# A change to a kernel

A Trainium2 kernel in Tile. Each change is traced through the code before it is run; then its result is given, and at the end why.

## The reference

~~~python
import numpy as np
import jax
import jax.numpy as jnp
def _softmax(x, axis=-1):
    return jax.nn.softmax(x, axis=axis)
def _gelu(x):
    return jax.nn.gelu(x, approximate=True)
def _silu(x):
    return jax.nn.silu(x)
def _sigmoid(x):
    return jax.nn.sigmoid(x)
def _layernorm(x, axis=-1, eps=1e-05):
    m = jnp.mean(x, axis=axis, keepdims=True)
    v = jnp.var(x, axis=axis, keepdims=True)
    return (x - m) / jnp.sqrt(v + eps)
def _scatter_add(tgt, idx, src, axis=0):
    return tgt.at[idx].add(src)
def _segment_sum(src, seg, n):
    return jax.ops.segment_sum(src, seg, n)
kernel_name = 'mk_sandwich_d1_jaxref_r2_a9e720'
def setup_inputs(seed: int=0):
    np.random.seed(seed)
    _w = jnp.asarray
    def _L0_attn_setup():
        import jax, jax.numpy as jnp
        import numpy as np
        H = 16
        W = 128
        NEG = -1000000000.0
        key = jax.random.key(seed)
        k1, k2 = jax.random.split(key)
        x = jax.random.normal(k1, (4, 2048, 512), dtype=jnp.float32)
        w_qkv = jax.random.normal(k2, (512, 1536), dtype=jnp.float32) * 0.02
        return {'x': x, 'w_qkv': w_qkv}
    _L0_attn_in = _L0_attn_setup()
    def _L0_ffn_setup():
        import jax, jax.numpy as jnp
        import numpy as np
        B, S, H, F, E = (8, 1024, 512, 2048, 8)
        INIT_LAMBDA = 0.2
        key = jax.random.key(seed)
        ks = jax.random.split(key, 12)
        std = 0.02
        return {'hidden_states': jax.random.normal(ks[0], (B, S, H), jnp.float32), 'gate_w1': jax.random.normal(ks[1], (H, H), jnp.float32) * 0.01, 'gate_b1': jnp.zeros((H,), jnp.float32), 'gate_w2': jax.random.normal(ks[2], (E, H), jnp.float32) * 0.01, 'gate_b2': jnp.full((E,), INIT_LAMBDA, jnp.float32), 'W1': jax.random.normal(ks[3], (F, H), jnp.float32) * std, 'b1': jax.random.normal(ks[4], (F,), jnp.float32) * std, 'W2': jax.random.normal(ks[5], (H, F), jnp.float32) * std, 'b2': jax.random.normal(ks[6], (H,), jnp.float32) * std, 'TW1': jax.random.normal(ks[7], (E, F, H), jnp.float32) * std, 'Tb1': jax.random.normal(ks[8], (E, F), jnp.float32) * std, 'TW2': jax.random.normal(ks[9], (E, H, F), jnp.float32) * std, 'Tb2': jax.random.normal(ks[10], (E, H), jnp.float32) * std}
    _L0_ffn_in = _L0_ffn_setup()
    _d = {'L0_attn_x': _L0_attn_in['x'], 'L0_attn_w_qkv': _L0_attn_in['w_qkv'], 'L0_ffn_gate_w1': _L0_ffn_in['gate_w1'], 'L0_ffn_gate_b1': _L0_ffn_in['gate_b1'], 'L0_ffn_gate_w2': _L0_ffn_in['gate_w2'], 'L0_ffn_gate_b2': _L0_ffn_in['gate_b2'], 'L0_ffn_W1': _L0_ffn_in['W1'], 'L0_ffn_b1': _L0_ffn_in['b1'], 'L0_ffn_W2': _L0_ffn_in['W2'], 'L0_ffn_b2': _L0_ffn_in['b2'], 'L0_ffn_TW1': _L0_ffn_in['TW1'], 'L0_ffn_Tb1': _L0_ffn_in['Tb1'], 'L0_ffn_TW2': _L0_ffn_in['TW2'], 'L0_ffn_Tb2': _L0_ffn_in['Tb2']}
    _x0 = _d['L0_attn_x']
    _d['L0_attn_x'] = jax.random.normal(jax.random.fold_in(jax.random.key(seed), 1), (4, 2048, 512), dtype=_x0.dtype)
    del _x0
    return _d
def reference(L0_attn_x, L0_attn_w_qkv, L0_ffn_gate_w1, L0_ffn_gate_b1, L0_ffn_gate_w2, L0_ffn_gate_b2, L0_ffn_W1, L0_ffn_b1, L0_ffn_W2, L0_ffn_b2, L0_ffn_TW1, L0_ffn_Tb1, L0_ffn_TW2, L0_ffn_Tb2):
    def _L0_attn_ref(x, w_qkv):
        import jax, jax.numpy as jnp
        import numpy as np
        H = 16
        W = 128
        NEG = -1000000000.0
        B, L, D = x.shape
        E = D // H
        nw = L // W
        qkv = x @ w_qkv
        q, k, v = jnp.split(qkv, 3, axis=-1)
        def to_win(t):
            return t.reshape(B, L, H, E).transpose(0, 2, 1, 3).reshape(B, H, nw, W, E)
        q, k, v = map(to_win, (q, k, v))
        pad = lambda t: jnp.pad(t, ((0, 0), (0, 0), (1, 1), (0, 0), (0, 0)))
        kp, vp = (pad(k), pad(v))
        k_ctx = jnp.concatenate([kp[:, :, i:i + nw] for i in range(3)], axis=3)
        v_ctx = jnp.concatenate([vp[:, :, i:i + nw] for i in range(3)], axis=3)
        scale = E ** (-0.5)
        scores = jnp.einsum('bhnqe,bhnke->bhnqk', q * scale, k_ctx)
        key_pos = (jnp.arange(nw)[:, None] - 1) * W + jnp.arange(3 * W)[None, :]
        valid = (key_pos >= 0) & (key_pos < L)
        scores = jnp.where(valid[None, None, :, None, :], scores, NEG)
        attn = jax.nn.softmax(scores, axis=-1)
        out = jnp.einsum('bhnqk,bhnke->bhnqe', attn, v_ctx)
        return out.reshape(B, H, L, E).transpose(0, 2, 1, 3).reshape(B, L, D)
    def _L0_ffn_ref(hidden_states, gate_w1, gate_b1, gate_w2, gate_b2, W1, b1, W2, b2, TW1, Tb1, TW2, Tb2):
        import jax, jax.numpy as jnp
        import numpy as np
        B, S, H, F, E = (8, 1024, 512, 2048, 8)
        INIT_LAMBDA = 0.2
        x = hidden_states
        h = jax.nn.relu(jnp.einsum('bsh,oh->bso', x, gate_w1) + gate_b1)
        g = jnp.einsum('bso,eo->bse', h, gate_w2) + gate_b2
        g = g.mean(axis=1)
        mW1 = W1 + jnp.einsum('be,efh->bfh', g, TW1)
        mb1 = b1 + g @ Tb1
        mW2 = W2 + jnp.einsum('be,ehf->bhf', g, TW2)
        mb2 = b2 + g @ Tb2
        u = jax.nn.gelu(jnp.einsum('bsh,bfh->bsf', x, mW1) + mb1[:, None, :])
        out = jnp.einsum('bsf,bhf->bsh', u, mW2) + mb2[:, None, :]
        return out
    x = L0_attn_x
    x = x + _layernorm(_L0_attn_ref(_layernorm(x, axis=-1), L0_attn_w_qkv), axis=-1)
    x = x + _layernorm(_L0_ffn_ref(_layernorm(x, axis=-1), L0_ffn_gate_w1, L0_ffn_gate_b1, L0_ffn_gate_w2, L0_ffn_gate_b2, L0_ffn_W1, L0_ffn_b1, L0_ffn_W2, L0_ffn_b2, L0_ffn_TW1, L0_ffn_Tb1, L0_ffn_TW2, L0_ffn_Tb2), axis=-1)
    return x
_drawn_inputs = setup_inputs
def setup_inputs(seed=0):
    import zlib
    import numpy as np
    out = dict(_drawn_inputs(seed))
    spreads = {'L0_ffn_gate_b1': (0.0, 0.737), 'L0_ffn_gate_b2': (0.20000000298023224, 0.2)}
    factors = {'L0_ffn_gate_w1': 3.548, 'L0_ffn_Tb1': 4.153, 'L0_ffn_Tb2': 2.72}
    for name, (base, spread) in spreads.items():
        noise = np.random.default_rng([zlib.crc32(name.encode()), seed]).standard_normal(out[name].shape)
        drawn = base * np.exp(spread * noise) if base else spread * noise
        out[name] = jnp.asarray(drawn.astype(out[name].dtype))
    for name, factor in factors.items():
        out[name] = (out[name] * factor).astype(out[name].dtype)
    return out
~~~

## The kernel

This version passes the check below.

~~~python
from contextlib import ExitStack
import concourse.bass as bass
import concourse.tile as tile
from concourse import mybir
from concourse.bass import ts
from concourse.masks import make_identity
from concourse._compat import with_exitstack
F32 = mybir.dt.float32
AF = mybir.ActivationFunctionType
ALU = mybir.AluOpType
AX = mybir.AxisListType
PSUM = bass.MemoryType.PSUM
DRAM = bass.MemoryType.DRAM
P = 128
NB, L, D = 4, 2048, 512
H, E = 16, 32
W = 128
NW = L // W
KC = D // P
TB = 512
WB = TB // W
NBLK = L // TB
FF = 2048
NX = 8
FC = FF // P
HX = NX // 2
EPS = 1e-5
QSCALE = float(E) ** -0.5
@with_exitstack
def sandwich(ctx: ExitStack, tc: tile.TileContext, x, w_qkv, gw1, gb1, gw2, gb2, w1, b1, w2, b2, tw1, tb1, tw2, tb2, out):
    nc = tc.nc
    ctx.enter_context(tc.manual_schedule())
    const = ctx.enter_context(tc.tile_pool(name="const", bufs=1))
    small = ctx.enter_context(tc.tile_pool(name="small", bufs=4))
    mix = ctx.enter_context(tc.tile_pool(name="mix", bufs=2))
    wp = ctx.enter_context(tc.tile_pool(name="wp", bufs=1))
    dram = ctx.enter_context(tc.tile_pool(name="dram", bufs=1, space=DRAM))
    NBK = NB * NBLK
    NWA = NB * NW
    NS = NWA * KC
    HC = FC // 2
    Q = D // 2
    ident = const.tile([P, P], F32, name="ident")
    ones = const.tile([1, P], F32, name="ones")
    mhalf = const.tile([P, 1], F32, name="mhalf")
    g_all = [const.tile([P, NX], F32, name=f"g{b}") for b in range(NB)]
    mb1_all = [const.tile([P, FC], F32, name=f"mb1_{b}") for b in range(NB)]
    gw1_sb = const.tile([P, KC, D], F32, name="gw1_sb")
    gw2_sb = const.tile([P, KC, NX], F32, name="gw2_sb")
    gb1_sb = const.tile([P, KC], F32, name="gb1_sb")
    gb2_row = const.tile([P, NX], F32, name="gb2_row")
    gb2_col = const.tile([NX, 1], F32, name="gb2_col")
    b1_sb = const.tile([P, FC], F32, name="b1_sb")
    tb1_sb = const.tile([P, NX, FC], F32, name="tb1_sb")
    b2_sb = const.tile([1, D], F32, name="b2_sb")
    tb2_sb = const.tile([NX, D], F32, name="tb2_sb")
    x1_d = {W_: dram.tile([P, D], F32, name=f"x1d_{W_}") for W_ in range(NWA)}
    xT_d = {K: dram.tile([P, KC, TB], F32, name=f"xTd_{K}") for K in range(NBK)}
    m1_d = {
        (b, c, i): dram.tile([P, 2, n, Q], F32, name=f"m1d_{b}_{c}_{i}")
        for b in range(NB)
        for c in range(0, HC, 2)
        for i, n in enumerate((4, 3))
    }
    m2_d = {b: dram.tile([P, 7, HC, Q], F32, name=f"m2d_{b}") for b in range(NB)}
    mb2_d = {b: dram.tile([P, D], F32, name=f"mb2d_{b}") for b in range(NB)}
    A11, A12, S1, S2, S4, S3, A22 = range(7)
    def stats(src, tag):
        st = small.tile([P, 6], F32, tag="st", name=f"st_{tag}")
        nc.vector.bn_stats(st, src)
        mv = small.tile([P, 2], F32, tag="mv", name=f"mv_{tag}")
        nc.vector.bn_aggr(mv, st)
        ve = small.tile([P, 1], F32, tag="ve", name=f"ve_{tag}")
        nc.gpsimd.tensor_scalar(ve, mv[:, 1:2], EPS, None, ALU.add)
        rs = small.tile([P, 1], F32, tag="rs", name=f"rs_{tag}")
        nc.gpsimd.tensor_tensor(rs, ve, mhalf, ALU.pow)
        return mv, rs
    def normalize(dst, src, sm):
        mv, rs = sm
        nc.vector.tensor_scalar(dst, src, mv[:, 0:1], rs, ALU.subtract, ALU.mult)
    def mixer():
        todo = [(b, s, c, e) for b in range(NB) for s in range(2) for c in range(HC) for e in range(NX)]
        ets, accs = {}, {}
        late = []
        def halves(t):
            return t.rearrange("(h c) p d -> c p h d", h=2)
        def load(n):
            b, s, c, e = todo[n]
            base, exps = ((w1, tw1), (w2, tw2))[s]
            if e == 0:
                acc = mix.tile([P, 2, D], F32, tag="acc", name=f"acc_{b}_{s}_{c}")
                nc.sync.dma_start(acc, halves(base)[c])
                accs[b, s, c] = acc
            et = mix.tile([P, 2, D], F32, tag="exps", bufs=4, name=f"exps_{b}_{s}_{c}_{e}")
            nc.sync.dma_start(et, halves(exps[e])[c])
            ets[n] = et
        def store(b, s, c, acc, sums):
            rows = acc.rearrange("p h (q d) -> p h q d", d=Q)
            if s == 0:
                early, later = (m1_d[b, c - c % 2, i][:, c % 2] for i in range(2))
                nc.sync.dma_start(early[:, A11 : A12 + 1, :], rows[:, 0])
                nc.sync.dma_start(early[:, S1 : S2 + 1, :], sums[:, 0:2, :])
                nc.sync.dma_start(later[:, S4 - 4, :], sums[:, 2, :])
                nc.sync.dma_start(later[:, S3 - 4 : A22 - 3, :], rows[:, 1])
            else:
                nc.sync.dma_start(m2_d[b][:, A11 : A12 + 1, c, :], rows[:, :, 0, :])
                nc.sync.dma_start(m2_d[b][:, S1 : S4 + 1, c, :], sums)
                nc.sync.dma_start(m2_d[b][:, S3 : A22 + 1, c, :], rows[:, :, 1, :])
        for n in range(3):
            load(n)
        for n, (b, s, c, e) in enumerate(todo):
            if n + 3 < len(todo):
                load(n + 3)
            for f in late:
                f()
            late = []
            acc = accs[b, s, c]
            nc.vector.scalar_tensor_tensor(acc, ets.pop(n), g_all[b][:, e : e + 1], acc, ALU.mult, ALU.add)
            yield
            if e == NX - 1:
                del accs[b, s, c]
                q = [[acc[:, h, j * Q : (j + 1) * Q] for j in range(2)] for h in range(2)]
                a11, a12, a21, a22 = (q[i][j] if s == 0 else q[j][i] for i in range(2) for j in range(2))
                sums = mix.tile([P, 3, Q], F32, tag="sums", bufs=1, name=f"sums_{b}_{s}_{c}")
                nc.vector.tensor_tensor(sums[:, 0, :], a21, a22, ALU.add)
                nc.vector.tensor_tensor(a21, a11, a21, ALU.subtract)
                nc.vector.tensor_tensor(sums[:, 1, :], sums[:, 0, :], a11, ALU.subtract)
                nc.vector.tensor_tensor(sums[:, 2, :], a12, sums[:, 1, :], ALU.subtract)
                late.append(lambda b=b, s=s, c=c, acc=acc, sums=sums: store(b, s, c, acc, sums))
                yield
        for f in late:
            f()
    def gate_matmuls(pm, xT, oc, kcs=range(KC)):
        for kc in kcs:
            nc.tensor.matmul(pm, lhsT=gw1_sb[:, kc, ts(oc, P)], rhs=xT[:, kc, :], start=(kc == 0), stop=(kc == KC - 1))
    def gate_sum(pm, K, oc, hsum, spare):
        hr = spare(f"hr_{K}_{oc}")
        k = K % NBLK
        nc.scalar.activation(hr, pm, AF.Relu, bias=gb1_sb[:, oc : oc + 1], accum_out=hsum[:, oc, k : k + 1])
    def gate_half(pm, xT, ocs, kcs):
        for n, oc in enumerate(ocs):
            for kc in kcs[n]:
                nc.tensor.matmul(
                    pm[:, n * Q : (n + 1) * Q],
                    lhsT=gw1_sb[:, kc, ts(oc, P)],
                    rhs=xT[:, kc, :],
                    start=(n == kc == 0),
                    stop=True,
                    skip_group_check=True,
                )
    def gate_half_sum(pm, ocs, col, spare):
        hr = spare(f"hrl_{ocs[0]}_{col}")
        for n, oc in enumerate(ocs):
            part = slice(n * Q, (n + 1) * Q)
            nc.scalar.activation(
                hr[:, part],
                pm[:, part],
                AF.Relu,
                bias=gb1_sb[:, oc : oc + 1],
                accum_out=hsum_of[NB - 1][:, oc, col : col + 1],
            )
    def gate_end(b, hsum, spare, bank):
        hm = small.tile([P, KC], F32, tag="hm", name=f"hm_{b}")
        gc = small.tile([NX, 1], F32, tag="gc", name=f"gc_{b}")
        hbs = []
        gcb = small.tile([NX, P], F32, tag="gcb", bufs=1, name=f"gcb_{b}")
        def means():
            nc.vector.tensor_reduce(hm, hsum, AX.X, ALU.add)
            nc.vector.tensor_scalar(hm, hm, 1.0 / L, None, ALU.mult)
            hb = spare(f"hb_{b}").rearrange("p (k t) -> p k t", t=P)
            nc.vector.tensor_copy(hb, hm.unsqueeze(2).to_broadcast([P, KC, P]))
            hbs.append(hb)
        def experts():
            pg = bank(f"pg_{b}")
            for kc in range(KC):
                nc.tensor.matmul(pg[:, :NX], lhsT=hbs[0][:, kc, :], rhs=gw2_sb[:, kc, :], start=(kc == 0), stop=(kc == KC - 1))
            for kc in range(KC):
                nc.tensor.matmul(
                    pg[:NX, NX : NX + 1],
                    lhsT=gw2_sb[:, kc, :],
                    rhs=hm[:, kc : kc + 1],
                    start=(kc == 0),
                    stop=(kc == KC - 1),
                )
            nc.vector.tensor_tensor(gc, pg[:NX, NX : NX + 1], gb2_col, ALU.add)
            nc.vector.tensor_tensor(g_all[b], pg[:, :NX], gb2_row, ALU.add)
            nc.vector.tensor_copy(gcb, gc.to_broadcast([NX, P]))
            mb1 = mb1_all[b]
            for e in range(NX):
                nc.vector.scalar_tensor_tensor(
                    mb1, tb1_sb[:, e, :], g_all[b][:, e : e + 1], b1_sb if e == 0 else mb1, ALU.mult, ALU.add
                )
        def biases():
            pb = bank(f"pb_{b}")
            nc.tensor.matmul(pb, lhsT=gcb, rhs=tb2_sb, start=True, stop=False)
            nc.tensor.matmul(pb, lhsT=ones, rhs=b2_sb, start=False, stop=True)
            mb2 = spare(f"mb2s_{b}")
            nc.vector.tensor_copy(mb2, pb)
            nc.sync.dma_start(mb2_d[b], mb2)
        return means, experts, biases
    win = {}
    oT_last = const.tile([P, KC, P], F32, name="oT_last")
    hsum_of = {
        b: const.tile([P, KC, NBLK + (b == NB - 1)], F32, name=f"hsum_{b}") for b in range(NB)
    }
    def out_transposes(W_, pt):
        for g in range(KC):
            nc.tensor.transpose(pt[:, g, :], win[W_]["oT"][:, g, :], ident)
    def out_scaled(W_, pt):
        st = win[W_]
        rden = small.tile([P, H], F32, tag="rden", name=f"rden_{W_}")
        nc.vector.reciprocal(rden, st["den"])
        a = st["a"]
        nc.vector.tensor_tensor(
            a.rearrange("p (h e) -> p h e", e=E),
            pt.rearrange("p g (r e) -> p (g r) e", e=E),
            rden.unsqueeze(2).to_broadcast([P, H, E]),
            ALU.mult,
        )
        st["sb"] = stats(a, f"b{W_}")
    def residual(W_):
        st = win[W_]
        x1 = st["x1"]
        normalize(x1, st["a"], st["sb"])
        nc.vector.tensor_tensor(x1, x1, st["x"], ALU.add)
        nc.sync.dma_start(x1_d[W_], x1)
        st["sc"] = stats(x1, f"c{W_}")
    def normed(W_):
        st = win[W_]
        normalize(st["xn2"], st["x1"], st["sc"])
    def xn2_transposes(W_, pt):
        for kc in range(KC):
            nc.tensor.transpose(pt[:, kc, :], win[W_]["xn2"][:, ts(kc, P)], ident)
    def xn2_store(W_, pt):
        K, w = divmod(W_, WB)
        xo = win[W_]["xo"]
        nc.scalar.copy(xo, pt)
        nc.sync.dma_start(xT_d[K][:, :, ts(w, P)], xo)
        del win[W_]
    xT_of, tT_of, w1_of = {}, {}, {}
    def load_block(K):
        xT_of[K] = wp.tile([P, KC, TB], F32, tag="w0", name=f"fxT_{K}")
        nc.sync.dma_start(xT_of[K], xT_d[K])
    def quarters(K):
        xT = xT_of[K]
        return [xT[:, 2 * i : 2 * i + 2, j * Q : (j + 1) * Q] for i in range(2) for j in range(2)]
    def right_sums(K):
        b11, b12, b21, b22 = quarters(K)
        t = tT_of[K] = wp.tile([P, 4, 2, Q], F32, tag="w1", name=f"tT_{K}")
        nc.vector.tensor_tensor(t[:, 0], b12, b11, ALU.subtract)
        nc.vector.tensor_tensor(t[:, 2], b22, b12, ALU.subtract)
        nc.vector.tensor_tensor(t[:, 1], b22, t[:, 0], ALU.subtract)
        nc.vector.tensor_tensor(t[:, 3], b21, t[:, 1], ALU.subtract)
    def load_first(b, c, i, pool, tag):
        w1_of[c, i] = pool.tile([P, 2, (4, 3)[i], Q], F32, tag=tag, name=f"w1_{c}_{i}_{b}")
        nc.sync.dma_start(w1_of[c, i], m1_d[b, c, i])
    blend = mixer()
    with ExitStack() as actx:
        qkvp = actx.enter_context(tc.tile_pool(name="qkvp", bufs=2))
        work = actx.enter_context(tc.tile_pool(name="work", bufs=2))
        wp2 = actx.enter_context(tc.tile_pool(name="wp2", bufs=1))
        ps_s = actx.enter_context(tc.tile_pool(name="ps_s", bufs=2, space=PSUM))
        ps_t = actx.enter_context(tc.tile_pool(name="ps_t", bufs=2, space=PSUM))
        ps_o = actx.enter_context(tc.tile_pool(name="ps_o", bufs=1, space=PSUM))
        ps_m = actx.enter_context(tc.tile_pool(name="ps_m", bufs=1, space=PSUM))
        def load_tile(K, t, tag, bufs):
            b, k = divmod(K, NBLK)
            xt = qkvp.tile([P, D], F32, tag=tag, bufs=bufs, name=f"{tag}_{K}_{t}")
            nc.sync.dma_start(xt, x[b, k * TB + t * P : k * TB + (t + 1) * P])
            return xt
        x_of, xs_of, xn_of, xnT_of, q_of, k_of, v_of, gT_of = {}, {}, {}, {}, {}, {}, {}, {}
        for t in range(WB):
            x_of[0, t] = load_tile(0, t, "x", 4)
        wqkv = [wp.tile([P, KC, D], F32, tag=f"w{i}", name=f"wqkv_{i}") for i in range(3)]
        for i in range(3):
            nc.sync.dma_start(wqkv[i], w_qkv[:, ts(i, D)].rearrange("(k p) o -> p k o", p=P))
        make_identity(nc, ident)
        nc.gpsimd.memset(ones, 1.0)
        nc.gpsimd.memset(mhalf, -0.5)
        def load_rest():
            nc.sync.dma_start(gw1_sb, gw1.rearrange("(k p) o -> p k o", p=P))
            nc.sync.dma_start(gw2_sb, gw2.rearrange("(k p) e -> p k e", p=P))
            nc.sync.dma_start(gb1_sb, gb1)
            nc.sync.dma_start(gb2_row, gb2.rearrange("e o -> o e").to_broadcast([P, NX]))
            nc.sync.dma_start(gb2_col, gb2)
            nc.sync.dma_start(b1_sb, b1)
            nc.sync.dma_start(tb1_sb, tb1)
            nc.sync.dma_start(b2_sb, b2)
            nc.sync.dma_start(tb2_sb, tb2)
        def norm_stats(K, t):
            xs_of[K, t] = stats(x_of[K, t], f"a{K}_{t}")
        def norm_tile(K, t):
            xn = xn_of[K, t] = x_of.pop((K, t))
            normalize(xn, xn, xs_of.pop((K, t)))
        def place_tile(K, t, evac):
            if t == 0:
                xnT_of[K] = qkvp.tile([P, KC, TB], F32, tag="xnT", bufs=2, name=f"xnT_{K}")
            pt = ps_t.tile([P, KC, P], F32, tag="pt", name=f"pt_a{K}_{t}")
            xn = xn_of.pop((K, t))
            for kc in range(KC):
                nc.tensor.transpose(pt[:, kc, :], xn[:, ts(kc, P)], ident)
            evac(xnT_of[K][:, :, ts(t, P)], pt)
        def project(K, i, m, pm, kcs=range(KC)):
            if m == 0 and kcs[0] == 0:
                d, name = (q_of, k_of, v_of)[i], "qkv"[i]
                d[K] = qkvp.tile([P, KC, TB], F32, tag=name, name=f"{name}_{K}")
            xnT = xnT_of[K]
            for kc in kcs:
                if i < 2:
                    l, r = wqkv[i][:, kc, ts(m, P)], xnT[:, kc, :]
                else:
                    l, r = xnT[:, kc, ts(m, P)], wqkv[2][:, kc, :]
                nc.tensor.matmul(pm, lhsT=l, rhs=r, start=(kc == 0), stop=(kc == KC - 1))
        def projected(K, i, m, pm):
            if i == 0:
                nc.scalar.mul(q_of[K][:, m, :], pm, QSCALE)
            elif i == 1:
                nc.vector.tensor_copy(k_of[K][:, m, :], pm)
            else:
                nc.scalar.copy(v_of[K][:, m, :], pm)
        def left_factors(i):
            w = wqkv[i]
            l11, l12, l21, l22 = (w[:, 2 * j : 2 * j + 2, h * Q : (h + 1) * Q] for h in range(2) for j in range(2))
            pool, tag = (wp2, f"s{i}") if i else (wp, "w3")
            s = pool.tile([P, 3, 2, Q], F32, tag=tag, name=f"wsum_{i}")
            nc.vector.tensor_tensor(s[:, 0], l21, l22, ALU.add)
            nc.vector.tensor_tensor(l21, l11, l21, ALU.subtract)
            nc.vector.tensor_tensor(s[:, 1], s[:, 0], l11, ALU.subtract)
            nc.vector.tensor_tensor(s[:, 2], l12, s[:, 1], ALU.subtract)
            lefts[i] = {"11": l11, "12": l12, "22": l22, "S1": s[:, 0], "S2": s[:, 1], "S3": l21, "S4": s[:, 2]}
        def right_factors(K, part):
            x = xnT_of[K]
            r11, r12, r21, r22 = (x[:, 2 * i : 2 * i + 2, j * Q : (j + 1) * Q] for i in range(2) for j in range(2))
            if part == 0:
                t = work.tile([P, 3, 2, Q], F32, tag="tx", bufs=1, name=f"tx_{K}")
                rights[K] = {"11": r11, "21": r21, "22": r22, "T1": t[:, 0], "T2": t[:, 1], "T3": r12, "T4": t[:, 2]}
                nc.vector.tensor_tensor(t[:, 0], r12, r11, ALU.subtract)
                nc.vector.tensor_tensor(t[:, 1], r22, t[:, 0], ALU.subtract)
            else:
                t = rights[K]
                nc.vector.tensor_tensor(r12, r22, r12, ALU.subtract)
                nc.vector.tensor_tensor(t["T4"], r21, t["T2"], ALU.subtract)
        lefts, rights, bank = {}, {}, {}
        products = (
            ("12", "21", True, (0, 0), False),
            ("11", "11", True, (0, 0), True),
            ("S2", "T2", False, (0, 1), False),
            ("S3", "T3", False, (1, 1), False),
            ("22", "T4", False, (1, 0), False),
            ("S1", "T1", True, (1, 1), True),
            ("S4", "22", False, (0, 1), True),
        )
        def product(K, i, u, half):
            l, r, begins, _, _ = products[u]
            if begins and half == 0:
                bank[0] = ps_m.tile([P, 2, Q], F32, tag="pm", name=f"pm_{K}_{i}_{u}")
            if u < 2 and half == 0:
                rights.setdefault(K, {"11": xnT_of[K][:, :2, :Q], "21": xnT_of[K][:, 2:, :Q]})
            left, right = lefts[i][l], rights[K][r]
            for kc in range(2):
                a, b = (left, right) if i < 2 else (right, left)
                nc.tensor.matmul(
                    bank[0][:, half, :],
                    lhsT=a[:, kc, ts(half, P)],
                    rhs=b[:, kc, :],
                    start=(begins and half == kc == 0),
                    stop=True,
                    skip_group_check=True,
                )
        def produced(K, i, u):
            d = (q_of, k_of, v_of)[i]
            if u == 0:
                d[K] = qkvp.tile([P, KC, TB], F32, tag="qkv"[i], name=f"{'qkv'[i]}_{K}")
            _, _, _, (row, col), added = products[u]
            if i == 2:
                row, col = col, row
            to = d[K][:, 2 * row : 2 * row + 2, col * Q : (col + 1) * Q]
            if added and i == 0:
                nc.vector.scalar_tensor_tensor(to, bank[0], QSCALE, to, ALU.mult, ALU.add)
            elif added:
                nc.vector.tensor_tensor(to, bank[0], to, ALU.add)
            elif i == 0:
                nc.scalar.mul(to, bank[0], QSCALE)
            else:
                nc.scalar.copy(to, bank[0])
        def span_of(W_):
            b, w = divmod(W_, NW)
            lo, hi = max(w - 1, 0), min(w + 1, NW - 1)
            return b * NW + lo, hi - lo + 1
        def open_window(W_):
            win[W_] = {
                "nm": small.tile([P, H], F32, tag="nm", name=f"nm_{W_}"),
                "den": small.tile([P, H], F32, tag="den", name=f"den_{W_}"),
                "pr": {},
                "prT": {},
            }
            if W_ == NWA - 1:
                win[W_]["oT"] = oT_last
                return
            win[W_] |= {
                **dict.fromkeys(("a", "x1", "xn2"), work.tile([P, D], F32, tag="x1", name=f"x1_{W_}")),
                "oT": work.tile([P, KC, P], F32, tag="oT", name=f"oT_{W_}"),
                "xo": work.tile([P, KC, P], F32, tag="xo", name=f"xo_{W_}"),
                "x": load_tile(W_ // WB, W_ % WB, "xr", 2),
            }
        def scores(i):
            W_, g = divmod(i, KC)
            lo, nk = span_of(W_)
            if g == 0:
                open_window(W_)
            st = win[W_]
            q = q_of[W_ // WB]
            runs = []
            for kb in sorted({j // WB for j in range(lo, lo + nk)}):
                js = [j for j in range(lo, lo + nk) if j // WB == kb]
                runs.append((kb, js[0] % WB, len(js), (js[0] - lo) * W))
            scs = [ps_s.tile([P, 2, TB], F32, tag="sc", name=f"sc_{i}_{u}") for u in range(2)]
            for r in range(4):
                rows = slice(r * E, (r + 1) * E)
                for kb, j0, nj, col in runs:
                    nc.tensor.matmul(
                        scs[r // 2][:, r % 2, col : col + nj * W],
                        lhsT=q[rows, g, ts(W_ % WB, W)],
                        rhs=k_of[kb][rows, g, j0 * W : (j0 + nj) * W],
                        start=True,
                        stop=True,
                    )
            for u in range(2):
                h = g * 4 + u * 2
                nc.vector.tensor_reduce(
                    st["nm"][:, h : h + 2], scs[u][:, :, : nk * W], AX.X, ALU.max, negate=True
                )
            st["sc", g] = scs
        def exponentials(i, heads):
            W_, g = divmod(i, KC)
            nk = span_of(W_)[1]
            st = win[W_]
            scs = st["sc", g]
            for r in heads:
                h = g * 4 + r
                pr = work.tile([P, 3 * W], F32, tag="pr", bufs=8, name=f"pr_{i}_{r}")
                nc.scalar.activation(
                    pr[:, : nk * W],
                    scs[r // 2][:, r % 2, : nk * W],
                    AF.Exp,
                    bias=st["nm"][:, h : h + 1],
                    accum_out=st["den"][:, h : h + 1],
                )
                st["pr"][h] = pr
        def turn(i, j):
            W_, g = divmod(i, KC)
            st = win[W_]
            pt = ps_t.tile([P, 4, W], F32, tag="pt", name=f"ptp_{i}_{j}")
            for r in range(4):
                nc.tensor.transpose(pt[:, r, :], st["pr"][g * 4 + r][:, ts(j, W)], ident)
            prT = work.tile([P, 4, W], F32, tag="prT", bufs=4, name=f"prT_{i}_{j}")
            nc.scalar.copy(prT, pt)
            st["prT"][g, j] = prT
        def values(i):
            W_, g = divmod(i, KC)
            lo, nk = span_of(W_)
            st = win[W_]
            if g == 0:
                st["po"] = ps_o.tile([P, KC, P], F32, tag="po", name=f"po_{W_}")
            for j in range(nk):
                kb, jj = divmod(lo + j, WB)
                prT = st["prT"].pop((g, j))
                for r in range(4):
                    h = g * 4 + r
                    nc.tensor.matmul(
                        st["po"][r * E : (r + 1) * E, g, :],
                        lhsT=v_of[kb][:, jj, h * E : (h + 1) * E],
                        rhs=prT[:, r, :],
                        start=(j == 0),
                        stop=(j == nk - 1),
                    )
            if g == KC - 1:
                nc.scalar.copy(st["oT"], st.pop("po"))
        slots = range(-16, NS + 64)
        fore = {i: None for i in slots}
        dense = {i: None for i in slots}
        aux = {i: [] for i in slots}
        rest = {i: [] for i in slots}
        first = {i: [] for i in slots}
        late = {i: [] for i in slots}
        for K in range(1, NBK):
            s0 = 4 * (4 * K - 5)
            if K > 1:
                for t in range(WB):
                    i = s0 - 14 + 4 * t if K > 2 else s0 + t - 3
                    rest[i - 2].append(lambda K=K, t=t: x_of.__setitem__((K, t), load_tile(K, t, "x", 4)))
                    rest[i].append(lambda K=K, t=t: norm_stats(K, t))
                    rest[i + 1].append(lambda K=K, t=t: norm_tile(K, t))
                    aux[s0 + t].append(lambda K=K, t=t: place_tile(K, t, nc.scalar.copy))
            if K > 1:
                for part in range(2):
                    rest[s0 + 4 + part].append(lambda K=K, part=part: right_factors(K, part))
            for i in range(3):
                for u in range(7):
                    (fore if u % 2 else dense)[s0 + 4 + 4 * i + (u + 1) // 2] = (
                        lambda half, K=K, i=i, u=u: product(K, i, u, half),
                        lambda K=K, i=i, u=u: produced(K, i, u),
                    )
        def spare(name):
            return work.tile([P, TB], F32, tag="hr", name=name)
        def spare_bank(name):
            return ps_t.tile([P, KC, P], F32, tag="pt", name=name).rearrange("p k t -> p (k t)")
        def load_gate(K):
            gT_of[K] = qkvp.tile([P, KC, TB], F32, tag="xnT", bufs=2, name=f"gT_{K}")
            nc.sync.dma_start(gT_of[K], xT_d[K])
        def gate_tile(K, oc, half):
            if half == 0:
                bank[0] = ps_m.tile([P, TB], F32, tag="pm", name=f"pmg_{K}_{oc}")
            gate_matmuls(bank[0], gT_of[K], oc, range(2 * half, 2 * half + 2))
        gate_at = {K: 4 * (4 * (K + 3) - 5) for K in range(11)} | {11: 204, 12: 220, 13: 236, 14: 248}
        for K, s0 in gate_at.items():
            first[s0 - 2].append(lambda K=K: load_gate(K))
            for oc in range(KC):
                dense[s0 + oc] = (
                    lambda half, K=K, oc=oc: gate_tile(K, oc, half),
                    lambda K=K, oc=oc: gate_sum(bank[0], K, oc, hsum_of[K // NBLK], spare),
                )
            if K % NBLK == NBLK - 1:
                b = K // NBLK
                for j, f in enumerate(gate_end(b, hsum_of[b], spare, spare_bank)):
                    late[s0 + KC + j].append(f)
        def load_gate_half():
            gT_of[NBK - 1] = qkvp.tile([P, KC, Q], F32, tag="xnT", bufs=2, name="gT_half")
            nc.sync.dma_start(gT_of[NBK - 1], xT_d[NBK - 1][:, :, :Q])
        def gate_half_tile(ocs, half):
            if half == 0:
                bank[0] = ps_m.tile([P, TB], F32, tag="pm", name=f"pmgl_{ocs[0]}")
            gate_half(bank[0], gT_of[NBK - 1], ocs, (range(KC), ()) if half == 0 else ((), range(KC)))
        rest[252].append(load_gate_half)
        for n, i in enumerate((254, 255)):
            ocs = (2 * n, 2 * n + 1)
            dense[i] = (
                lambda half, ocs=ocs: gate_half_tile(ocs, half),
                lambda ocs=ocs: gate_half_sum(bank[0], ocs, NBLK - 1, spare),
            )
        def via_pt(fill, use, W_, tag):
            pt = ps_t.tile([P, KC, P], F32, tag="pt", name=f"{tag}_{W_}")
            fill(W_, pt)
            use(W_, pt)
        for W_ in range(NWA - 1):
            aux[4 * W_ + 4].append(lambda W_=W_: via_pt(out_transposes, out_scaled, W_, "pto"))
            rest[4 * W_ + 5].append(lambda W_=W_: residual(W_))
            rest[4 * W_ + 6].append(lambda W_=W_: normed(W_))
            i = 4 * W_ + 8 if W_ < 58 and W_ % WB != 1 else 4 * W_ + 7
            aux[i].append(lambda W_=W_: via_pt(xn2_transposes, xn2_store, W_, "ptx"))
        first[240].append(lambda: load_first(0, 0, 0, wp, "w2"))
        first[240].append(lambda: load_first(0, 0, 1, wp, "w3"))
        first[240].append(lambda: load_block(0))
        rest[243].append(lambda: right_sums(0))
        for t in range(WB):
            norm_stats(0, t)
        for t in range(WB):
            norm_tile(0, t)
            place_tile(0, t, nc.scalar.copy)
        for t in range(WB):
            x_of[1, t] = load_tile(1, t, "x", 4)
        load_rest()
        for n, (i, m) in enumerate((i, m) for i in range(3) for m in range(KC)):
            if n % 2 == 0:
                pair = ps_s.tile([P, 2, TB], F32, tag="sc", name=f"pm0_{n}")
            project(0, i, m, pair[:, n % 2, :])
            projected(0, i, m, pair[:, n % 2, :])
            if m == KC - 1:
                left_factors(i)
            if n in (2, 3, 4, 5):
                norm_stats(1, n - 2)
            if n in (5, 6, 7, 8):
                norm_tile(1, n - 5)
            if n in (8, 9, 10, 11):
                place_tile(1, n - 8, nc.vector.tensor_copy)
        for part in range(2):
            right_factors(1, part)
        scores(0)
        exponentials(0, range(4))
        MIXED = (0, 0, 1, 2, 1, 1, 1, 2, 1, 1, 1, 2, 1, 1, 2, 2)
        for i in range(NS):
            W_, g = divmod(i, KC)
            nk = span_of(W_)[1]
            for f in first[i]:
                f()
            if i + 1 < NS:
                scores(i + 1)
            more = i + 1 < NS
            if fore[i]:
                fore[i][0](0)
                fore[i][0](1)
                if more:
                    exponentials(i + 1, (0, 1))
                fore[i][1]()
            for f in rest[i]:
                f()
            if i >= 84:
                for _ in range(MIXED[i % 16]):
                    next(blend)
            turn(i, 0)
            turn(i, 1)
            if dense[i]:
                dense[i][0](0)
            if more:
                exponentials(i + 1, (2,) if fore[i] else (0, 1))
            if nk == 3:
                turn(i, 2)
            if more:
                exponentials(i + 1, (3,) if fore[i] else (2, 3))
            if dense[i]:
                dense[i][0](1)
                dense[i][1]()
            for f in aux[i][:1]:
                f()
            values(i)
            for f in aux[i][1:] + late[i]:
                f()
    with ExitStack() as fctx:
        wts = fctx.enter_context(tc.tile_pool(name="wts", bufs=1, reuse_waits="tile"))
        io = fctx.enter_context(tc.tile_pool(name="io", bufs=2, reuse_waits="tile"))
        ps_x = fctx.enter_context(tc.tile_pool(name="ps_x", bufs=2, space=PSUM, reuse_waits="tile"))
        ps_y = fctx.enter_context(tc.tile_pool(name="ps_y", bufs=1, space=PSUM, reuse_waits="tile"))
        x1s, us, t1s, w2s, mb2_of = {}, {}, {}, {}, {}
        sets = [(K, c) for K in range(NBK) for c in range(0, HC, 2)]
        def home(c, i):
            return (wts, f"w1_{c}_{i}") if c else (wp, f"w{2 + i}")
        def left(n, which):
            i, j = divmod(which, 4)
            return w1_of[sets[n][1], i][:, :, j]
        def product(bank, factor, right, start):
            for f in range(2):
                for kc in range(2):
                    nc.tensor.matmul(
                        bank[:, f, :],
                        lhsT=factor[:, f, kc * P : (kc + 1) * P],
                        rhs=right[:, kc, :],
                        start=(start and f == 0 and kc == 0),
                        stop=True,
                        skip_group_check=True,
                    )
        def gelu(K, c, u, half, src):
            for f in range(2):
                nc.scalar.activation(
                    u[:, f, half * Q : (half + 1) * Q],
                    src[:, f, :],
                    AF.Gelu_apprx_tanh,
                    bias=mb1_all[K // NBLK][:, c + f : c + f + 1],
                )
        def begin(n):
            K, c = sets[n]
            b11, b12, b21, b22 = quarters(K)
            for cc in (c, c + HC):
                us[cc] = wts.tile([P, 2, TB], F32, tag=f"u{cc}", name=f"u{cc}_{K}")
            S = {
                "u": us[c],
                "u_": us[c + HC],
                "X": ps_x.tile([P, 2, Q], F32, tag="x", name=f"px_{n}"),
                "Z": ps_x.tile([P, 2, Q], F32, tag="z", name=f"pz_{n}"),
            }
            for name in "av":
                S[name] = io.tile([P, 2, Q], F32, tag="cp", bufs=5, name=f"cp{name}_{n}")
            product(S["X"], left(n, A11), b11, True)
            nc.scalar.copy(S["a"], S["X"])
            product(S["Z"], left(n, S1), tT_of[K][:, 0], True)
            nc.scalar.copy(S["v"], S["Z"])
            return S
        def middle(n, S, before, step):
            K, c = sets[n]
            b11, b12, b21, b22 = quarters(K)
            t, X, Z = tT_of[K], S["X"], S["Z"]
            Y = ps_y.tile([P, 2, Q], F32, tag="y", bufs=1, name=f"py_{n}")
            product(Y, left(n, A12), b21, True)
            step()
            nc.vector.tensor_tensor(S["a"], Y, S["a"], ALU.add)
            product(X, left(n, S2), t[:, 1], False)
            S["b"] = io.tile([P, 2, Q], F32, tag="cp", bufs=5, name=f"cpb_{n}")
            nc.scalar.copy(S["b"], X)
            if before:
                end(*before)
            gelu(K, c, S["u"], 0, S["a"])
            product(Z, left(n, S4), b22, False)
            step()
            nc.vector.tensor_tensor(S["b"], Z, S["b"], ALU.add)
            product(X, left(n, S3), t[:, 2], False)
            step()
            nc.vector.tensor_tensor(S["v"], X, S["v"], ALU.add)
            step()
        def end(n, S):
            K, c = sets[n]
            product(S["X"], left(n, A22), tT_of[K][:, 3], False)
            gelu(K, c, S["u"], 1, S["b"])
            gelu(K, c + HC, S["u_"], 1, S["v"])
            gelu(K, c + HC, S["u_"], 0, S["X"])
            b12, b22 = S["u"][:, :, Q:], S["u_"][:, :, Q:]
            t1s[c] = wts.tile([P, 2, Q], F32, tag=f"t1_{c}", name=f"t1_{c}_{K}")
            nc.gpsimd.tensor_tensor(t1s[c], b12, S["u"][:, :, :Q], ALU.subtract)
            nc.gpsimd.tensor_tensor(b12, b22, b12, ALU.subtract)
            b, k = divmod(K, NBLK)
            if k == NBLK - 1 and b + 1 < NB:
                for i in range(2):
                    load_first(b + 1, c, i, *home(c, i))
        order = [A11, S1, A12, S2, S4, S3, A22]
        def load_second(g):
            K, j = divmod(g, 7)
            if K < NBK:
                w2s[g] = wts.tile([P, HC, Q], F32, tag="w2s", bufs=3, name=f"w2s_{g}")
                nc.sync.dma_start(w2s[g], m2_d[K // NBLK][:, order[j]])
        def product2(K, j, bank, right, start, closing=None):
            w = w2s.pop(7 * K + j)
            for c in range(HC):
                if c == 2 and closing:
                    end(*closing)
                for t in range(2):
                    nc.tensor.matmul(
                        bank[:, t, :],
                        lhsT=right(c - c % 2)[:, c % 2, ts(t, P)],
                        rhs=w[:, c, :],
                        start=(start and c == t == 0),
                        stop=True,
                        skip_group_check=True,
                    )
            load_second(7 * K + j + 3)
        def bank2(tag, name):
            return ps_y.tile([P, 2, Q], F32, tag=tag, name=name)
        def second(K, closing, steps, load_x1):
            mb = mb2_of[K // NBLK]
            mlo, mhi = (mb[:, i * Q : (i + 1) * Q].unsqueeze(1).to_broadcast([P, 2, Q]) for i in range(2))
            y = {h: io.tile([P, 2, D], F32, tag=f"y{h}", bufs=1, name=f"y{h}_{K}") for h in range(2)}
            (c11, c21), (c12, c22) = ((y[h][:, :, :Q], y[h][:, :, Q:]) for h in range(2))
            add = lambda out, bank, other: nc.vector.tensor_tensor(out, bank, other, ALU.add)
            b11 = lambda c: us[c][:, :, :Q]
            t3 = lambda c: us[c][:, :, Q:]
            b21 = lambda c: us[c + HC][:, :, :Q]
            b22 = lambda c: us[c + HC][:, :, Q:]
            t1 = lambda c: t1s[c]
            X, Z, Y = bank2("x2", f"px2_{K}"), bank2("z2", f"pz2_{K}"), bank2("y2", f"py2_{K}")
            product2(K, 0, X, b11, True, closing)
            steps()
            add(c11, X, mlo)
            yield
            product2(K, 1, Z, t1, True)
            steps()
            add(c22, Z, mhi)
            yield
            product2(K, 2, Y, b21, True)
            for c in range(0, HC, 2):
                nc.gpsimd.tensor_tensor(t1s[c], b22(c), t1s[c], ALU.subtract)
            steps()
            add(c11, Y, c11)
            yield
            product2(K, 3, X, t1, False)
            for c in range(0, HC, 2):
                nc.gpsimd.tensor_tensor(b21(c), b21(c), t1s[c], ALU.subtract)
            steps()
            add(c12, X, mlo)
            yield
            product2(K, 4, Z, b22, False)
            steps()
            add(c12, Z, c12)
            load_x1(K, 2)
            load_x1(K, 3)
            yield
            product2(K, 5, X, t3, False)
            steps()
            add(c21, X, mhi)
            add(c22, X, c22)
            yield
            Y = bank2("y2", f"py2b_{K}")
            product2(K, 6, Y, b21, True)
            sm = [stats(y[1][:, t, :], f"d{K}_{t + 2}") for t in range(2)]
            steps()
            add(c21, Y, c21)
            for t in range(2):
                finish(K, t + 2, y[1][:, t, :], sm[t])
            for t in range(2):
                pending.append((K, t, y[0][:, t, :], stats(y[0][:, t, :], f"d{K}_{t}")))
                load_x1(K, t)
            yield
        def load_x1(K, t):
            x1s[K, t] = io.tile([P, D], F32, tag="x1", name=f"fx1_{K}_{t}")
            nc.sync.dma_start(x1s[K, t], x1_d[K * WB + t])
        def finish(K, t, y, sm):
            b, k = divmod(K, NBLK)
            x1 = x1s.pop((K, t))
            normalize(y, y, sm)
            nc.vector.tensor_tensor(x1, x1, y, ALU.add)
            nc.sync.dma_start(out[b, k * TB + t * P : k * TB + (t + 1) * P], x1)
        last = NWA - 1
        gT_last = []
        places = [io.tile([P, 2, D], F32, tag=f"y{h}", bufs=1, name=f"last_{h}") for h in range(2)]
        win[last] |= {
            "a": places[0][:, 0, :],
            "xo": places[0][:, 1, :].rearrange("p (k t) -> p k t", t=P),
            "x1": places[1][:, 0, :],
            "xn2": places[1][:, 1, :],
            "x": io.tile([P, D], F32, tag="x1", name="x_last"),
        }
        def in_bank(fill, use):
            pt = bank2("x2", f"pl_{use.__name__}").rearrange("p a (b t) -> p (a b) t", t=P)
            fill(last, pt)
            use(last, pt)
        def spare(name):
            return io.tile([P, 2, Q], F32, tag="cp", bufs=5, name=name).rearrange("p a b -> p (a b)")
        def spare_bank(name):
            return ps_x.tile([P, 2, Q], F32, tag="x", name=name).rearrange("p a b -> p (a b)")
        def load_gate_last():
            gT_last.append(wp.tile([P, KC, Q], F32, tag="w0", name="gT_last"))
            nc.sync.dma_start(gT_last[0], xT_d[NBK - 1][:, :, Q:])
        def gate_last(n):
            ocs = (2 * n, 2 * n + 1)
            pm = ps_x.tile([P, 2, Q], F32, tag="xz"[n], name=f"pmg_last_{n}").rearrange("p a b -> p (a b)")
            gate_half(pm, gT_last[0], ocs, (range(KC), range(KC)))
            gate_half_sum(pm, ocs, NBLK, spare)
        last_end = gate_end(NB - 1, hsum_of[NB - 1], spare, spare_bank)
        hooks = {
            ("set", 0): [lambda: in_bank(out_transposes, out_scaled)],
            ("set", 1): [lambda: residual(last)],
            ("set", 2): [lambda: normed(last)],
            ("set", 3): [lambda: in_bank(xn2_transposes, xn2_store)],
            ("product", 0, 0): [load_gate_last],
            ("product", 0, 2): [lambda: gate_last(0), lambda: gate_last(1)],
            ("product", 0, 4): [last_end[0]],
            ("product", 0, 5): [last_end[1]],
            ("product", 0, 6): [last_end[2]],
        }
        for c in range(0, HC, 2):
            for i in range(2):
                if c:
                    load_first(0, c, i, *home(c, i))
        nc.sync.dma_start(win[last]["x"], x[NB - 1, L - P :])
        for g in range(3):
            load_second(g)
        pending = []
        def step():
            next(blend, None)
        def steps():
            for _ in range(3):
                next(blend, None)
        def nothing():
            pass
        for K in range(NBK):
            b, k = divmod(K, NBLK)
            if k == 0:
                mb2_of[b] = io.tile([P, D], F32, tag="mb2", bufs=1, name=f"mb2_{b}")
                nc.sync.dma_start(mb2_of[b], mb2_d[b])
            before = None
            for c in range(0, HC, 2):
                n = K * (HC // 2) + c // 2
                S = begin(n)
                middle(n, S, before, nothing if K == 0 or (k == NBLK - 1 and b + 1 < NB) else step)
                before = (n, S)
                if pending:
                    finish(*pending.pop(0))
                for f in hooks.get(("set", n), ()):
                    f()
            for j, _ in enumerate(second(K, before, steps, load_x1)):
                if j == 3 and K + 1 < NBK:
                    load_block(K + 1)
                if j == 5 and K + 1 < NBK:
                    right_sums(K + 1)
                for f in hooks.get(("product", K, j), ()):
                    f()
        for p in pending:
            finish(*p)
_INS = ["x", "w_qkv", "gw1", "gb1", "gw2", "gb2", "w1", "b1", "w2", "b2", "tw1", "tb1", "tw2", "tb2"]
def kernel(
    L0_attn_x,
    L0_attn_w_qkv,
    L0_ffn_gate_w1,
    L0_ffn_gate_b1,
    L0_ffn_gate_w2,
    L0_ffn_gate_b2,
    L0_ffn_W1,
    L0_ffn_b1,
    L0_ffn_W2,
    L0_ffn_b2,
    L0_ffn_TW1,
    L0_ffn_Tb1,
    L0_ffn_TW2,
    L0_ffn_Tb2,
):
    import numpy as np
    import concourse.bacc as bacc
    from concourse.bass_utils import run_bass_kernel_spmd
    a = np.asarray
    laid = {
        "x": a(L0_attn_x),
        "w_qkv": a(L0_attn_w_qkv),
        "gw1": a(L0_ffn_gate_w1).T,
        "gb1": a(L0_ffn_gate_b1).reshape(KC, P).T,
        "gw2": a(L0_ffn_gate_w2).T,
        "gb2": a(L0_ffn_gate_b2).reshape(NX, 1),
        "w1": a(L0_ffn_W1).reshape(FC, P, KC, P).transpose(0, 3, 2, 1).reshape(FC, P, D),
        "b1": a(L0_ffn_b1).reshape(FC, P).T,
        "w2": a(L0_ffn_W2).T.reshape(FC, P, D),
        "b2": a(L0_ffn_b2).reshape(1, D),
        "tw1": a(L0_ffn_TW1).reshape(NX, FC, P, KC, P).transpose(0, 1, 4, 3, 2).reshape(NX, FC, P, D),
        "tb1": a(L0_ffn_Tb1).reshape(NX, FC, P).transpose(2, 0, 1),
        "tw2": a(L0_ffn_TW2).transpose(0, 2, 1).reshape(NX, FC, P, D),
        "tb2": a(L0_ffn_Tb2),
    }
    nc = bacc.Bacc("TRN2", target_bir_lowering=False, num_devices=1)
    arrays, args = {}, []
    for name in _INS:
        arr = np.ascontiguousarray(laid[name])
        arrays[f"in_{name}"] = arr
        args.append(nc.dram_tensor(f"in_{name}", arr.shape, mybir.dt.from_np(arr.dtype), kind="ExternalInput").ap())
    args.append(nc.dram_tensor("out_0", (NB, L, D), F32, kind="ExternalOutput").ap())
    with tile.TileContext(nc) as tc:
        sandwich(tc, *args)
    r = run_bass_kernel_spmd(nc, [arrays], core_ids=[0])
    return r.results[0]["out_0"]
~~~

## The check

Each version is built for the chip and then run in the instruction-level simulator with its race detector on. The run must end, and the outputs must be finite and agree with the reference within bounds. A version can fail by a data race, a semaphore race, a deadlock, NaN or inf, wrong values, a read of memory that it has not written, or a refusal by the build. The simulator fills memory that was never written with NaN and refuses most reads of bytes that still belong to an earlier tile. Tile gives a tile its slot at its first write; tiles of one tag take their slots in the order in which the code first writes them, while other ready work may be reordered; a deadlock over slots is found when the kernel is built.

## Change 1, to the kernel above

~~~diff
--- before.py
+++ after.py
@@ -577,7 +577,7 @@
             right_factors(1, part)
         scores(0)
         exponentials(0, range(4))
-        MIXED = (0, 0, 1, 2, 1, 1, 1, 2, 1, 1, 1, 2, 1, 1, 2, 2)
+        MIXED = (0, 0, 1, 2, 1, 1, 2, 2, 1, 1, 1, 2, 1, 1, 2, 2)
         for i in range(NS):
             W_, g = divmod(i, KC)
             nk = span_of(W_)[1]
@@ -831,13 +831,12 @@
         for g in range(3):
             load_second(g)
         pending = []
-        def step():
-            next(blend, None)
-        def steps():
-            for _ in range(3):
-                next(blend, None)
-        def nothing():
-            pass
+        def mixing(*counts):
+            counts = iter(counts)
+            def steps():
+                for _ in range(next(counts)):
+                    next(blend, None)
+            return steps
         for K in range(NBK):
             b, k = divmod(K, NBLK)
             if k == 0:
@@ -847,13 +846,19 @@
             for c in range(0, HC, 2):
                 n = K * (HC // 2) + c // 2
                 S = begin(n)
-                middle(n, S, before, nothing if K == 0 or (k == NBLK - 1 and b + 1 < NB) else step)
+                if n < 2:
+                    step = mixing(0, 0, 0, 0)
+                elif K == 0 or (k == NBLK - 1 and b + 1 < NB):
+                    step = mixing(0, 1, 0, 1)
+                else:
+                    step = mixing(1, 1, 1, 1)
+                middle(n, S, before, step)
                 before = (n, S)
                 if pending:
                     finish(*pending.pop(0))
                 for f in hooks.get(("set", n), ()):
                     f()
-            for j, _ in enumerate(second(K, before, steps, load_x1)):
+            for j, _ in enumerate(second(K, before, mixing(3, 3, 3, 3, 3, 2, 1), load_x1)):
                 if j == 3 and K + 1 < NBK:
                     load_block(K + 1)
                 if j == 5 and K + 1 < NBK:
~~~

### Trace

1. The diff, hunk by hunk.
 - `MIXED[6]` goes from 1 to 2. This moves `next(blend)` calls in attention, and so the tags `acc`, `exps`, `sums` and the DRAM tiles `m1_d`, `m2_d`.
 - `step`, `steps` and `nothing` give way to `mixing(*counts)`, a closure over an iterator.
 - `middle` gets zeros for `n < 2`, `(0,1,0,1)` for the rest of K=0 and for K=3, 7, 11, and `(1,1,1,1)` otherwise.
 - `second` gets `(3,3,3,3,3,2,1)` instead of three per call.
 - No shape, PSUM bank, tag or index changes; only the position of mixer instructions in the stream moves.

2. Could an iterator run out? `next(counts)` raises StopIteration when empty, and inside the generator `second` that becomes a RuntimeError. `middle` calls `step()` after Y, after Z's `S4`, after X's `S3`, and once after the `S["v"]` add: four calls, four counts, and `step` is rebuilt for each set. `second` calls `steps()` once after each of the seven `product2` calls: seven calls, seven counts, rebuilt per K. The inner `next(blend, None)` has a default. Names: `nothing` has no other user, and `steps` inside `second` is its parameter. No Python failure.

3. Length of the mixer. `todo` has 4·2·8·8 = 512 entries, each with one yield, plus one more at `e == NX - 1`, 64 in all: 576 yields. Each batch takes 144 calls, 72 for s=0 and 72 for s=1. The store of a finished `acc` sits in `late` and is emitted in the call after the sums call. So `m1_d` of batch b is fully stored in call 144b+73, and `m2_d` of batch b in call 144b+145. For b=3 the latter is call 577, where the final `for f in late` runs and the generator ends.

4. Calls made in attention. Mixing starts at i=84, index 4. The new table sums to 20 and its entries 4..15 to 17. So 84..95 give 17 and 96..255 give 10·20 = 200: 217 calls (before: 16 + 190 = 206). The bare `next(blend)` there cannot be exhausted, since 217 < 577.

5. Is `g_all[b]` written before the mixer reads it? Batch 0: K=3 has s0 = 76, so `experts` stands at late[81], before i=84. Batch 1: K=7 has s0 = 140, `experts` at late[145]; its first read is call 145. Through i=191 the count is 17 + 6·20 = 137, so call 145 falls after i=191. Batch 2: `experts` at late[209], first read in call 289, past all of attention. Batch 3: `last_end[1]` runs at `("product", 0, 5)` in K=0; its first read is call 433, far later. The lead is shorter than before, but every write precedes its read.

6. Early loads of the blended weights. `load_first(0, 0, i, ...)` is at first[240]; the count through i=239 is 17 + 9·20 = 197, against 73 needed. The c=2,4,6 loads and `load_second(0..2)` come after 217 calls, against 73 and 145 needed. Both close.

7. Running count in the FFN. K=0: sets 0 and 1 give 0, sets 2 and 3 give 2 each, `second` gives 18: 22, so 239. K=1 and 2: 16 + 18 = 34 each, so 307. K=3: 4·2 + 18 = 26, so 333. K=4..6 add 102, so 435; K=7, 461; K=8..10, 563 at the start of K=11.

8. First-layer loads sit in `end`, at k = 3. Batch 1's start in K=3 from 307 on, needing 217. Batch 2's start in K=7 from 435 on, needing 361. Batch 3's start in K=11 from 563 on, needing 505. All stores are emitted earlier, so each load follows its write.

9. Second-layer loads are the tight ones. `load_second(7 * K + j + 3)` reaches the next batch at j=4 of K=3, 7, 11, before that j's `steps()`. At that point the sets have given 8 and j=0..3 have given 3+3+3+3 = 12. Batch 1: 307 + 20 = 327 against 289. Batch 2: 435 + 20 = 455 against 433. Batch 3: 563 + 20 = 583 against 577. As a cross-check, the old counts gave 206 + 21 + 2·37 + 21 + 3·37 + 21 + 3·37 + 12 = 577 for the last, exactly the need; the new version gains six calls of margin. The thinner tail `2, 1` comes only at j=5 and 6, after the load.

10. Does the doubled call at index 6 upset slots? In one i, two calls emit load(n+3), stt n, load(n+4), stt n+1. `exps` has 4 buffers, so load(n+4) takes the slot of entry n, whose only reader is already emitted. `acc` has 2: a new one is loaded at e=5 of the current group, and the older group's store was emitted in the first call of the current group. `sums` has one buffer; its store is emitted in the next call, and the next write is eight entries on. No slot depends on a later instruction.

11. Could the newly added calls in K=0, sets 2 and 3, deadlock beside the last window? Their loads join the sync queue after the residual's store `nc.sync.dma_start(x1_d[W_], x1)`, emitted at set 1. That store waits on Vector work emitted before the new `scalar_tensor_tensor`. The new Vector work waits for an `exps` load issued three entries earlier, at a group's start also for the `acc` load issued with it, and, at a group's end, for the earlier store of `sums`. The cycle needs an instruction to wait on a later one, and none does. `cp`, `x`, `z`, `y` are not touched by the mixer, so PSUM order is unchanged.

12. Operands: `scalar_tensor_tensor(acc, ets.pop(n), g_all[b][...], acc, ...)` is all SBUF starting at partition 0, so the mismatched-quadrant hazard that the Trainium skill's VectorE page describes does not arise. DRAM order between `store` and the loads is between tiles of the `dram` pool, one per batch, so nothing is overwritten; the write-to-read dependency follows code order, which steps 6 to 9 give.

13. Weighing. The riskiest access is the load of `m2_d[3]` at K=11, j=4, and `load_second(7 * K + j + 3)` meets it at 583 calls against 577. Counts of closures match, gates are written before they are read, and no slot cycle appears. A pass is forecast.

Verdict before the run: it passes the check (chance of passing: 94 in 100).

### Result

The version passed the check. It also gave the right result on a Trainium2 chip.

## Why change 1 passed

A near version produced NaN or inf:

~~~text
NonfiniteError: m2d_3_206 has 32768 nan elements, 12.5%
~~~

From that version to this one:

~~~diff
--- before.py
+++ after.py
@@ -578,5 +578,5 @@
         scores(0)
         exponentials(0, range(4))
-        MIXED = (0, 0, 1, 2, 1, 1, 1, 2, 1, 1, 1, 2, 1, 1, 2, 2)
+        MIXED = (0, 0, 1, 2, 1, 1, 2, 2, 1, 1, 1, 2, 1, 1, 2, 2)
         for i in range(NS):
             W_, g = divmod(i, KC)
~~~

The place most easily broken is the load of batch 3's blended second-layer weights. `load_second(7 * K + j + 3)` reaches g = 84 at K=11, j=4, and reads `m2_d[3]`. Tile orders this read only after stores that the code has already issued, and the last of them (c=7) is issued in mixer call 577, when the generator runs its final `for f in late`.

With `MIXED` summing to 20, attention makes 217 calls, K=11 starts at 563, and the load comes after 8 + 12 more: 583.

The near version keeps the new `mixing` counts but the old `MIXED`, sum 19. Attention then makes 206 calls, K=11 starts at 552, and the load comes at 572. The c=6 store is out (call 568); the c=7 store is not. The plane read is 128·8·256 = 262144 elements, and one missing c is 128·256 = 32768, or 12.5%, exactly the message's figures for `m2d_3_206`. The rule comes from the code's count; the NaN fill of unwritten memory is the checker's.

The line that protects is `MIXED = (0, 0, 1, 2, 1, 1, 2, 2, 1, 1, 1, 2, 1, 1, 2, 2)`.

The trace in hindsight. The forecast was right. Step 9 decided it: 583 calls against 577, and it named the very load, `m2_d[3]` at K=11, j=4, that the near version reads too early. Its cross-check, old version exactly 577, also recounts. Steps 3, 4, 7 and 8 recount to the same figures: 577, 217, 563 and 505. No count proves false; only the words `one per batch` in step 12 are inexact, since they hold for `m2_d` while `m1_d` has eight tiles per batch, which changes nothing in the argument. The result settles the slot question of step 10 and the queue question of step 11, and the right result on the chip covers that run.

To carry over. When a change shifts how many steps of a generator are pulled at each point, sum the calls up to each load of its output and compare with the call that issues the last store; a load issued earlier in code order does not wait for that store.
